# A change to a kernel

A Trainium2 kernel in raw Bass. Each change is traced through the code before it is run; then its result is given, and at the end why.

## The inputs

From the reference program:

~~~python
kernel_name = 'mk_gnn_resnorm_d4_gnn_r32_1283e8'
~~~

The reference program's inputs, by name, type and shape:

~~~text
x: float32 [50000, 128]
src: int32 [25000]
dst: int32 [25000]
edge_attr_16: float32 [25000, 16]
edge_type_8: int32 [25000]
edge_weight: float32 [25000]
edge_weight1: float32 [25000, 1]
L0_gnn_Wl0: float32 [128, 128]
L0_gnn_bl0: float32 [128]
L0_gnn_Wr0: float32 [128, 128]
L0_gnn_Wl1: float32 [128, 128]
L0_gnn_bl1: float32 [128]
L0_gnn_Wr1: float32 [128, 128]
L0_gnn_Wl2: float32 [128, 128]
L0_gnn_bl2: float32 [128]
L0_gnn_Wr2: float32 [128, 128]
L1_gnn_bond_W: float32 [16, 128]
L1_gnn_bond_b: float32 [128]
L1_gnn_eps: float32 [1]
L1_gnn_W1: float32 [128, 256]
L1_gnn_b1: float32 [256]
L1_gnn_W2: float32 [256, 128]
L1_gnn_b2: float32 [128]
L2_gnn_t: float32 [128]
L2_gnn_W1: float32 [128, 128]
L2_gnn_b1: float32 [128]
L2_gnn_g1: float32 [128]
L2_gnn_be1: float32 [128]
L2_gnn_W2: float32 [128, 128]
L2_gnn_b2: float32 [128]
L2_gnn_g2: float32 [128]
L2_gnn_be2: float32 [128]
L2_gnn_Wt: float32 [128, 128]
L2_gnn_bt: float32 [128]
L3_gnn_W1: float32 [8, 128, 128]
L3_gnn_loop_w1: float32 [128, 128]
L3_gnn_b1: float32 [128]
L3_gnn_W2: float32 [8, 128, 128]
L3_gnn_loop_w2: float32 [128, 128]
L3_gnn_b2: float32 [128]
~~~

## The kernel

This version passes the check below. Parts that the changes do not touch are left out, as marked.

~~~python
from contextlib import ExitStack
import concourse.bass as bass
from concourse import mybir
F32 = mybir.dt.float32
F16 = mybir.dt.float16
I32 = mybir.dt.int32
U16 = mybir.dt.uint16
ALU = mybir.AluOpType
ACT = mybir.ActivationFunctionType
AX = mybir.AxisListType
P = 128
N, E, D = 50000, 25000, 128
# ... lines 13 to 18 left out
PAIR = 2 * HALF
# ... lines 20 to 22 left out
NPAIR = -(-N // PAIR)
NHALF = 2 * NPAIR
BLOCKS = PAIR // P
# ... lines 26 to 37 left out
SAGE, GIN, GCN, RGCN = "sage", "gin", "gcn", "rgcn"
class Round:
    def __init__(self, kind, layer, source, out, res=None, relu=False, norm=False):
        self.kind, self.layer, self.source, self.out = kind, layer, source, out
# ... lines 42 to 44 left out
        self.semaphore, self.base = semaphore, base
class StepSemaphores:
    PAIRS = ("loaded", "put", "feature_stored", "residual", "scaled_stored", "dinv_loaded")
    NAMES = ("taken", "high", "low", "every", "out", "feature", "rows", "rows_copied", "turned", "turn_copied", "agg",
             "bn", "var", "std", "rstd", "moved", "normed", "copied", "turned_edges", "masked_done", "masked_used",
             "hidden_made", "hidden_done", "scaled", "emb_done", "emb_used", "gelu_done", "weighed_edges",
             "gain_step", "gained", "bn2", "var2", "std2", "rstd2", "moved2", "normed2", "sum_made")
    def __init__(self, shared, totals, part, rel):
# ... lines 53 to 58 left out
        rows, last, gin, gcn, two = part == 0, part >= 2, part == 3, part >= 4, part == 5
        self.loaded, self.stored = pair("loaded", 16 * NPAIR), pair("put", 16 * NPAIR)
# ... lines 61 to 67 left out
        self.rows_copied = one("rows_copied", NHALF)
# ... lines 69 to 71 left out
        self.feature_stored = pair("feature_stored", 16 * NPAIR, not last or two)
        self.scaled_stored = pair("scaled_stored", 16 * NPAIR, gin)
        self.scaled = one("scaled", NPAIR, gin or part == 4)
        self.dinv_loaded = pair("dinv_loaded", 16 * NPAIR, gcn)
        self.gain_step, self.gained = one("gain_step", NPAIR, gcn), one("gained", NPAIR, gcn)
        self.bn2, self.var2, self.std2 = one("bn2", NPAIR, two), one("var2", NPAIR, two), one("std2", NPAIR, two)
        self.rstd2, self.moved2, self.normed2 = one("rstd2", NPAIR, two), one("moved2", NPAIR, two), one("normed2", NPAIR, two)
        self.sum_made = one("sum_made", NHALF, two)
# ... lines 80 to 85 left out
        self.res_loaded = pair("residual", 16 * NPAIR, last and part != 4)
        self.bn_done = one("bn", NHALF, last)
        self.var_done = one("var", NPAIR, last)
        self.std_done = one("std", NPAIR, last)
        self.rstd_done = one("rstd", NPAIR, last)
        self.moved = one("moved", NPAIR, last)
        self.normed = one("normed", NPAIR, last)
# ... lines 93 to 100 left out
ROUNDS = [
    Round(SAGE, 0, "x", "s1", relu=True),
    Round(SAGE, 1, "s1", "s2", relu=True),
    Round(SAGE, 2, "s2", "x1", res="x", norm=True),
# ... lines 105 to 107 left out
    Round(RGCN, 1, "x3", "s1", relu=True),
    Round(RGCN, 2, "s1", "out", res="x3", norm=True),
]
NROUNDS = len(ROUNDS)
def part_of(rd):
    return {(SAGE, 0): 0, (SAGE, 1): 1, (SAGE, 2): 2, (RGCN, 1): 1, (RGCN, 2): 2, (GIN, 0): 3, (GCN, 1): 4, (GCN, 2): 5}[rd.kind, rd.layer]
def build_gnn(nc, A, out_ap, rounds=ROUNDS):
    ctx = ExitStack()
    with ctx:
# ... lines 117 to 145 left out
        res_in = sb("res_in", [P, BLOCKS, D])
# ... lines 147 to 173 left out
        bt = sb("bt", [P, D])
        col_i = h_t[:, 0, :].bitcast(I32)
        lane_i = agg_t[:, 0, 0:2 * P].bitcast(I32)
        odd_i = agg_t[:, 1, 0:2 * NPAIR + 2].bitcast(I32)
# ... lines 178 to 188 left out
        dst_i = flat(res_in[:, 0:2, :])[:, 0:TILES].bitcast(I32)
        etype_f = flat(o[:, 2:4, :])[:, 0:TILES]
        etype_i = flat(res_in[:, 2:4, :])[:, 0:TILES].bitcast(I32)
        dst_rows = res_in[0:HT, 4:6, :].bitcast(I32)
        before, diag = (edge_v[:, k, :] for k in range(2))
# ... lines 194 to 197 left out
        tile_no, odd_f = flat(v[:, 2:4, :])[:, 0:TILES], flat(v[:, 4:6, :])[:, 0:2 * NPAIR + 2]
        chosen, mirror = t_rep[0:NHALF, 0:NHALF + 1], bt[:, :]
# ... lines 200 to 256 left out
        per_batch = [BATCH + (rd.kind in (GIN, RGCN)) for rd in rounds]
        landed_before = [TURNS * sum(per_batch[:r]) for r in range(len(rounds))]
        def round_weights(rd):
            def rep(name):
                return A[name].partition_broadcast(P)
            if rd.kind == GIN:
# ... lines 263 to 267 left out
            if rd.kind == GCN:
                k = rd.layer
                out = [(w[:, 0, :], A[f"L2_gnn_W{k}"]), (bias[:, :], rep(f"L2_gnn_b{k}")),
                       (gain[:, :], rep(f"L2_gnn_g{k}")), (shift[:, :], rep(f"L2_gnn_be{k}"))]
                if k == 1:
                    out += [(w[:, 1, :], A["L2_gnn_Wt"]), (t_col[:, :], A["L2_gnn_t"].rearrange("(p o) -> p o", o=1)),
                            (bt[:, :], rep("L2_gnn_bt"))]
                return out
            k = rd.layer
# ... lines 277 to 289 left out
        S = [StepSemaphores(shared, totals, part_of(rd), rd.kind == RGCN) for rd in rounds]
        weights_in = sem("weights_in")
        weights_of = [16 * len(round_weights(rd)) if rd.kind != SAGE else 0 for rd in rounds]
# ... lines 293 to 296 left out
        def is_last(it):
            return isinstance(it, int) and it == NPAIR - 1
        def exists(it):
            return not isinstance(it, int) or 0 <= it < NPAIR
# ... lines 301 to 327 left out
        def half_of(it, a):
            return (0 if isinstance(it, int) and it == NPAIR - 1 else it * (-PAIR) + TOP) + a * HALF
# ... lines 330 to 339 left out
        def wait(eng, counted, value):
            if not isinstance(value, int) or value > 0:
                eng.wait_ge(counted.semaphore, value + counted.base)
        def run_steps(eng, step, end=NPAIR - 1, begin=2, extra=1):
            for it in range(begin):
                step(it)
            with eng.Fori(begin, end) as it:
                step(it)
            for it in range(end, NPAIR + extra):
                step(it)
        def all_stored(eng, r):
            for counted_ in S[r].stored + (S[r].scaled_stored if rounds[r].kind == GIN else []) + (
                    S[r].feature_stored if part_of(rounds[r]) == 5 else []):
                wait(eng, counted_, 16 * NPAIR)
# ... lines 354 to 367 left out
        def batch_list(eng, kind, pair):
            end, begin = packed(words[0:1, bass.ds(pair * 2 - 1, 2)], kind)
            return batch_in_word(eng, begin), batch_in_word(eng, end)
# ... lines 371 to 379 left out
        def _(sp):
# ... lines 381 to 393 left out
            sp.wait_ge(types_ready, 1)
            sp.dma_start(type_dram.rearrange("b (j e) -> (b j) e", e=P).rearrange("(q t) e -> t q e", q=2), type_rows
                         ).then_inc(types_stored, 16)
            def sage(r, rd, k):
                q = S[r]
                features = feature[0 if k == 1 else 1]
                source_rows, res_rows = dram["x" if k in (1, 2) else rd.source], dram[rd.res or "x"]
                def load(it, a):
                    if not exists(it):
                        return
                    wait(sp, q.out_done if k else q.turned, it * 2 + (a - 1))
                    if k in (1, 2):
                        sp.dma_start(half_buf(h_in, a), half_block(features, it, a)).then_inc(q.loaded[a].semaphore, 16)
                    else:
                        sp.dma_start(half_buf(h_in, a), half_rows(source_rows, it, a)).then_inc(q.loaded[a].semaphore, 16)
                    if k >= 4:
# ... lines 410 to 422 stand in the diff
                        return
                    for a in range(2):
                        if isinstance(it, int) and it == NPAIR - 1:
                            wait(sp, q.scaled_stored[a], 16 * it)
                    wait(sp, q.scaled, it + 1)
                    for a in range(2):
                        sp.dma_start(half_rows(dram["s1"], it, a), half_buf(u, a)).then_inc(q.scaled_stored[a].semaphore, 16)
                def store_feature(it, a):
                    if exists(it):
                        wait(sp, q.feature_done, it * 2 + (a + 1))
                        sp.dma_start(half_block(feature[k], it, a), half_buf(u, a)).then_inc(q.feature_stored[a].semaphore, 16)
                def next_weights():
                    if r + 1 == len(rounds) or rounds[r + 1].kind == SAGE:
                        return
                    wait(sp, q.rows_done, NHALF)
                    if k == 4:
                        wait(sp, q.gained, NPAIR)
                    for dst_ap, src_ap in round_weights(rounds[r + 1]):
                        sp.dma_start(dst_ap, src_ap).then_inc(R[r + 1].weights_in, 16)
                def store_turned(it, a):
                    if exists(it):
                        wait(sp, q.turn_copied, it * 2 + (a + 1))
                        sp.dma_start(half_block(feature[0], it, a), turned_rows[a]
                                     ).then_inc(q.feature_stored[a].semaphore, 16)
                def store_table(it, a):
                    if not exists(it):
                        return
                    if isinstance(it, int) and it == NPAIR - 1 and a == 0:
                        next_weights()
                    if isinstance(it, int) and it == NPAIR - 1:
                        for a_ in range(2):
                            wait(sp, q.stored[a_], 16 * it)
                    wait(sp, q.rows_copied, it * 2 + (a + 1))
                    sp.dma_start(half_rows(dram[rd.out], it, a), half_buf(o, a)).then_inc(q.stored[a].semaphore, 16)
                def store_rows(it):
                    if not exists(it):
                        return
                    if isinstance(it, int) and it == NPAIR - 1:
                        next_weights()
                    for a in range(2):
                        if isinstance(it, int) and it == NPAIR - 1:
                            wait(sp, q.stored[a], 16 * it)
                    wait(sp, q.scaled if k == 4 else q.normed2 if k == 5 else q.normed, it + 1)
                    for a in range(2):
                        sp.dma_start(half_rows(dram[rd.out], it, a), half_buf(o, a)).then_inc(q.stored[a].semaphore, 16)
                def step(it):
                    load(it + 1, 0)
                    if k == 3:
                        residual(it, 0)
                        load(it + 1, 1)
                        residual(it, 1)
                        store_scaled(it - 2)
                        store_rows(it - 1)
# ... lines 476 to 489 stand in the diff
                        store_table(it - 1, 0)
                    elif k == 1:
                        store_feature(it, 0)
                        store_table(it - 1, 1)
                    load(it + 1, 1)
                    if k == 0:
                        store_feature(it, 0)
                        store_table(it - 1, 1)
                    elif k == 1:
                        store_feature(it, 1)
                        store_table(it, 0)
                    else:
                        store_rows(it - 1)
                if k >= 4:
                    sp.wait_ge(dinv_stored, 16)
                load(0, 0)
                load(0, 1)
                if r == 1:
                    for dst_ap, src_ap in bond_weights:
                        sp.dma_start(dst_ap, src_ap).then_inc(bond_in, 16)
# ... lines 510 to 516 stand in the diff
                    for a in range(2):
                        wait(sp, q.feature_stored[a], 16 * NPAIR)
            for dst_ap, src_ap in sage_weights:
                sp.dma_start(dst_ap, src_ap).then_inc(sage_weights_in, 16)
            for r, rd in enumerate(rounds):
                s = R[r]
                if r:
                    all_stored(sp, r - 1)
                if rd.kind == SAGE:
                    sage(r, rd, rd.layer)
                    continue
                sage(r, rd, part_of(rd))
            all_stored(sp, len(rounds) - 1)
        @block.gpsimd
        def _(pool):
            nc.gpsimd.iota(col_i[:, :], pattern=[[1, ROWS], [ROWS, P]], base=0, channel_multiplier=0).then_inc(iotas, 1)
            nc.gpsimd.iota(lane_i[:, :], pattern=[[1, 2 * P]], base=0, channel_multiplier=0).then_inc(iotas, 1)
            nc.gpsimd.iota(odd_i[:, :], pattern=[[2, NPAIR + 1], [4, 2]], base=-1, channel_multiplier=0).then_inc(iotas, 1)
            nc.gpsimd.iota(row_i[:, :], pattern=[[0, 1]], base=0, channel_multiplier=1).then_inc(iotas, 1)
            nc.gpsimd.iota(base_i[:, :], pattern=[[-PAIR, NPAIR], [HALF, 2]], base=TOP,
# ... lines 537 to 613 left out
            for r, rd in enumerate(rounds):
                s = R[r]
                src_d = dram[rd.source]
                if rd.kind == GIN:
# ... lines 618 to 621 left out
                sage(r, src_d, int(rd.kind == RGCN), ew if rd.kind == GCN else inv_e)
        @block.scalar
        def _(act):
            PT = mybir.EngineType.Activation
            act.wait_ge(lists_in, 16)
            act.wait_ge(sage_weights_in, 16 * len(sage_weights))
            def sage(r, k, rel):
# ... lines 629 to 633 left out
                def batch(e):
                    if k == 3:
                        wait_apart(act, q.weighed, e + 1)
                        nc.scalar.activation(msg[:, bass.ds(e * BATCH, BATCH), 0:D], edge_v[:, :, :], ACT.Copy
# ... lines 638 to 642 left out
                    if rel:
                        for part, (j0, j1) in enumerate(QUARTERS):
                            wait_apart(act, q.masked_used, e * (2 * REL) + (REL * (part + 2)))
                            nc.scalar.activation(
                                msg[:, bass.ds(e * BATCH + j0, j1 - j0), 0:D],
                                related[part][:, 0:(j1 - j0) * D].rearrange("p (j d) -> p j d", d=D), ACT.Copy
                                ).then_inc(q.hi_done.semaphore, 1)
                        return
                    nc.scalar.activation(msg[:, bass.ds(e * BATCH, BATCH), 0:D],
                                         raw[:, bass.ds((e % RING) * BATCH, BATCH), :], ACT.Copy).then_inc(q.hi_done.semaphore, 1)
# ... lines 653 to 661 left out
                def turn_copy(it, a):
# ... lines 663 to 666 left out
                    nc.scalar.activation(h_t[:, a, :], p_tr[:, :], ACT.Copy).then_inc(q.turn_copied.semaphore, 1)
                def sums_out(it, a):
# ... lines 669 to 672 left out
                    nc.scalar.activation(agg_t[:, a, :], p_agg[:, a, :], ACT.Copy).then_inc(q.feature_done.semaphore, 1)
# ... lines 674 to 692 left out
                def table_out(it, a):
# ... lines 694 to 697 left out
                    nc.scalar.activation(half_buf(o, a), (p_dense if rel else p_wide)[:, a, :], ACT.Copy).then_inc(q.rows_copied.semaphore, 1)
# ... lines 699 to 703 left out
                def normalise(it, halves=(0, 1)):
                    if not exists(it):
                        return
                    if halves[0] == 0:
                        wait(act, q.moved, it + 1)
                        for a in range(2):
                            wait(act, q.stored[a], it * 16)
                        if k == 3:
                            wait(act, q.scaled, it)
                        act.sem_inc(passed, 1)
                    for b in range(ROWS * halves[0], ROWS * (halves[-1] + 1)):
                        last = nc.scalar.activation(o[:, b, :], tile_ap(v_ring, (it % 2) * BLOCKS + b), ACT.Identity,
                                                    bias=nmr[0][:, b:b + 1], scale=rstd[0][:, b:b + 1])
                    if halves[-1] == 1:
                        last.then_inc(q.normed.semaphore, 1)
                def relu_out(it, a):
                    if exists(it):
                        wait_apart(act, q.rows_done, it * 2 + (a + 1))
                        nc.scalar.activation(flat(v_ring[:, bass.ds((it % 2) * BLOCKS + 4 * a, 4), :]), p_dense[:, a, :], ACT.Relu
                                             ).then_inc(q.rows_copied.semaphore, 1)
                def normalise_rows(it):
# ... lines 725 to 731 stand in the diff
                                                    bias=nmr[0][:, b:b + 1], scale=rstd[0][:, b:b + 1])
                    last.then_inc(q.normed.semaphore, 1)
                def scale_rows(it):
                    if not exists(it):
                        return
                    wait(act, q.gained, it + 1)
                    for a in range(2):
# ... lines 739 to 745 stand in the diff
                    if exists(it):
                        wait(act, q.var2, it + 1)
                        nc.scalar.activation(std[1][:, :], mv[1][:, :, 1:2].rearrange("p b o -> p (b o)"), ACT.Sqrt,
                                             bias=eps_col[:, 0:1]).then_inc(q.std2.semaphore, 1)
                def rows_turned(it, a):
                    if exists(it):
                        wait(act, q.turned, it * 2 + (a + 1))
                        wait(act, q.feature_stored[a], it * 16)
                        nc.scalar.activation(turned_rows[a], p_tr[:, :], ACT.Copy).then_inc(q.turn_copied.semaphore, 1)
                def second_normalise(it):
                    if not exists(it):
                        return
                    wait(act, q.moved2, it + 1)
                    wait(act, q.turned, it * 2)
                    for a in range(2):
                        wait(act, q.stored[a], it * 16)
                    for b in range(BLOCKS):
                        last = nc.scalar.activation(o[:, b, :], total[:, b, :], ACT.Identity,
                                                    bias=nmr[1][:, b:b + 1], scale=rstd[1][:, b:b + 1])
                    last.then_inc(q.normed2.semaphore, 1)
# ... lines 766 to 780 stand in the diff
                        relu_out(it - 1, 1)
                        second_normalise(it - 3)
                        rows_turned(it - 4, 1)
                        deviation(it - 1)
                        relu_out(it, 0)
                        rows_turned(it - 3, 0)
                        normalise_rows(it - 1)
                        second_deviation(it - 2)
                        return
                    if k == 0:
                        turn_copy(it, 1)
                        feature_out(it, 0)
                        table_out(it - 1, 1)
                        turn_copy(it + 1, 0)
                        feature_out(it, 1)
                        table_out(it, 0)
                    elif k == 1:
# ... lines 798 to 803 left out
                        hidden(it, 0)
                        deviation(it - 1)
                        sums_out(it + 1, 0)
                        normalise(it - 1, (0,))
                        hidden(it, 1)
                        normalise(it - 1, (1,))
                    else:
                        feature_out(it, 1)
                        deviation(it - 1)
                        feature_out(it + 1, 0)
                        normalise(it - 1)
                if k == 3:
                    gelu(0)
                early_batches(act, PT, batch)
                if k == 0:
                    turn_copy(0, 0)
                elif k == 3:
# ... lines 821 to 827 stand in the diff
                    sage(r, rd.layer, False)
                    if rd.layer == 2:
                        act.wait_ge(deg_ready, 1)
                        nc.scalar.activation(dinv[:, :], dinv[:, :], ACT.Sqrt).then_inc(deg_root, 1)
                    continue
                act.wait_ge(s.weights_in, weights_of[r] + s.weights_before)
                sage(r, part_of(rd), rd.kind == RGCN)
        @block.tensor
        def _(pe):
            PT = mybir.EngineType.PE
            pe.wait_ge(prep_to_pe, 1)
            for q in range(4):
                last = nc.tensor.transpose(p_tr[0:NHALF, q * NHALF:(q + 1) * NHALF],
                                           touch[0:HT, q, :], ident[0:HT, 0:HT])
            last.then_inc(pe_prep, 1)
            pe.wait_ge(prep_to_pe, 2)
            nc.tensor.matmul(p_edge[0:NHALF + 1, 0:1], before[0:NHALF, 0:NHALF + 1], n_items[0:NHALF, 0:1],
# ... lines 845 to 872 left out
            def sage(r, k, rel):
# ... lines 874 to 984 left out
                def biased_rows(it, a):
                    if not exists(it):
                        return
                    wait(pe, q.rows_copied, it * 2 + (a - 1))
# ... lines 989 to 995 left out
                def layer_rows(it, a):
                    if not exists(it):
                        return
                    wait(pe, q.rows_copied, it * 2 + (a - 1))
# ... lines 1000 to 1005 left out
                def residual_sum(it, a):
                    if not exists(it):
                        return
                    wait(pe, q.gained, it)
                    nc.tensor.matmul(p_wide[:, a, :], ones_half, shift_parts, start=True, stop=True, skip_group_check=True)
                    wait(pe, q.res_loaded[a], it * 16 + 16)
                    nc.tensor.matmul(p_wide[:, a, :], ident[:, :], half_buf(res_in, a), start=False, stop=True,
                                     skip_group_check=True).then_inc(q.sum_made.semaphore, 1)
# ... lines 1014 to 1021 left out
                def rows(it, a):
# ... lines 1023 to 1025 left out
                    wait(pe, q.rows_copied, it * 2 + (a - 1))
# ... lines 1027 to 1033 left out
                def step(it):
                    if exists(it + 1):
                        if k == 3:
                            these, (now, after) = odd_list(pe, PT, it * 2 + 1)
                        elif rel:
                            (e0, e1, e2), (now, after) = later_list(pe, PT, it * 2 + 1)
                            these = e1, e2
                        else:
                            now, after = pair_list(pe, PT, it * 2 + 1)[0]
                    elif exists(it):
                        now = single_list(pe, PT, it * 2 + 1)
                    if k == 3:
                        if exists(it + 1):
                            each_batch(pe, *these, batch)
                        if exists(it):
                            first_half(it, 1, now)
                        hidden(it, 0)
                        biased_rows(it - 1, 1)
                        if exists(it + 1):
                            wait_apart(pe, q.lo_done, these[1])
                            first_half(it + 1, 0, after)
# ... lines 1055 to 1057 left out
                    if k >= 4:
                        if exists(it):
                            first_half(it, 1, now)
# ... lines 1061 to 1065 left out
                        if exists(it + 1):
                            first_half(it + 1, 0, after)
# ... lines 1068 to 1071 left out
                    if exists(it):
                        first_half(it, 1, now)
# ... lines 1074 to 1078 left out
                    if exists(it + 1):
                        if rel:
                            wait_apart(pe, q.lo_done, these[0] * 2)
                        first_half(it + 1, 0, after)
# ... lines 1083 to 1100 left out
                run_steps(pe, step, begin=3 if k >= 4 else 2, extra=3 if k == 5 else 2 if k == 4 else 1)
            for r, rd in enumerate(rounds):
                s = R[r]
                if rd.kind == SAGE:
                    sage(r, rd.layer, False)
                    continue
                pe.wait_ge(s.weights_in, weights_of[r] + s.weights_before)
                if rd.kind == GCN and rd.layer == 1:
# ... lines 1109 to 1111 left out
                sage(r, part_of(rd), rd.kind == RGCN)
        @block.vector
        def _(dve):
            PT = mybir.EngineType.DVE
# ... lines 1116 to 1141 left out
            V.tensor_scalar(mirror, colf[:, :], rowf[:, 0:1], float(P - 1), ALU.add, ALU.is_equal)
# ... lines 1143 to 1149 left out
            link(V.tensor_scalar(last_tile, last_tile, 1.0, None, ALU.add))
            link(V.tensor_tensor(last_tile, last_tile, col[0][:, :], ALU.mult))
            link(V.tensor_scalar(last_tile, last_tile, -1.0, None, ALU.add))
# ... lines 1153 to 1162 left out
            link(V.tensor_tensor(low, low, rows, ALU.add))
# ... lines 1164 to 1166 left out
            for q in range(2):
                V.tensor_scalar(col[q][0:HT, :], rowf[0:HT, :], -1.0, float(2 * P - q * HT), ALU.mult, ALU.add)
                V.tensor_scalar(col[2 + q][0:HT, :], rowf[0:HT, :], float(1 + q * HT), None, ALU.add)
                V.tensor_scalar(high, basef[0:HT, :], t_max[:, q:q + 1], None, ALU.is_le)
                link(V.tensor_scalar(both, basef[0:HT, :], float(HALF - 1), t_min[:, q:q + 1], ALU.add, ALU.is_ge))
# ... lines 1172 to 1181 left out
            link(V.tensor_scalar(first, near, -1.0, float(2 * P), ALU.mult, ALU.add))
            link(V.tensor_tensor(first, first, some, ALU.mult))
            link(V.tensor_scalar(first, first, float(TILES - EVERY), None, ALU.min))
            link(V.tensor_scalar(last1, first, float(EVERY), None, ALU.add))
            link(V.tensor_tensor(last1, last1, far, ALU.max))
            link(V.scalar_tensor_tensor(out=some, in0=last1, scalar=float(-EVERY), in1=first,
                                        op0=ALU.add, op1=ALU.subtract))
            link(V.tensor_scalar(o[g, 1, 0:GROUPS], colf[g, 0:GROUPS], float(GROUP), some, ALU.mult, ALU.is_lt))
            link(V.tensor_reduce(n_items[g, :], o[g, 1, 0:GROUPS], AX.X, ALU.add))
            link(V.tensor_scalar(some, n_items[g, :], float(-GROUP), float(TILES - EVERY), ALU.mult, ALU.add))
            link(V.tensor_tensor(first, first, some, ALU.min))
            link(V.tensor_scalar(last1, n_items[g, :], float(GROUP), float(EVERY), ALU.mult, ALU.add))
            link(V.tensor_tensor(last1, last1, first, ALU.add))
# ... lines 1195 to 1199 left out
            link(V.scalar_tensor_tensor(out=seen, in0=seen, scalar=-0.5 * AHEAD * BATCH, in1=p_wide[g, 0, g],
                                        op0=ALU.mult, op1=ALU.add))
            link(V.tensor_reduce(needed, seen, AX.X, ALU.max))
            link(V.tensor_scalar(o[g, 1, 0:BATCHES], colf[g, 0:BATCHES], float(BATCH), needed, ALU.mult, ALU.is_lt))
            link(V.tensor_reduce(n_batches[g, :], o[g, 1, 0:BATCHES], AX.X, ALU.add))
            link(V.tensor_scalar(some, rowf[g, :], 1.0 / 3.0, 0.5, ALU.mult, ALU.add))
# ... lines 1206 to 1215 left out
            link(V.tensor_tensor(list2_f[g, 1:2], list2_f[g, 1:2], first, ALU.add))
# ... lines 1217 to 1220 left out
            for q in range(2):
                V.tensor_scalar(tile_col[q], rowf[0:HT, :], float(q * HT), None, ALU.add)
# ... lines 1223 to 1225 left out
            def runs(out, flags, source):
# ... lines 1227 to 1232 left out
                link(V.tensor_tensor_scan(out, flags, run_ones, 0.0, ALU.mult, ALU.add))
# ... lines 1234 to 1255 left out
            link(V.tensor_tensor(at_first, at_first, at_last, ALU.add))
            dve.wait_ge(pe_prep, 6)
            link(V.tensor_tensor(at_first, at_first, in_tile, ALU.add))
            link(V.tensor_scalar(at_first, at_first, -1.0, 1.0, ALU.add, ALU.max))
# ... lines 1260 to 1262 left out
            def sage_round(r, k, rel):
                q, rounds_s = S[r], R[r]
                def embedded_sum(e):
                    wait_apart(dve, q.batch_in, e + 1)
                    for part, (j0, j1) in enumerate(QUARTERS):
                        wait_apart(dve, q.emb_done, 2 * e + (part + 1))
                        V.tensor_tensor(
                            edge_v[:, j0:j1, :], raw[:, bass.ds((e % RING) * BATCH + j0, j1 - j0), :],
                            embedded[part][:, 0:(j1 - j0) * D].rearrange("p (j d) -> p j d", d=D), ALU.add
# ... lines 1272 to 1312 left out
                def first_onehots(it, a, t0):
                    if k:
                        wait(dve, q.out_done, it * 2 + (a - 1))
                    elif rel:
                        wait(dve, q.turned, it * 2 + (a - 1))
                    for j in range(EVERY):
                        last = compare(it, a, EVERY * a + j, (t0 + j).with_bounds(min_val=0, max_val=TILES - 1))
                    last.then_inc(q.every_ready.semaphore, 1)
# ... lines 1321 to 1328 left out
                def next_items(it):
                    if not exists(it + 1):
                        if exists(it):
                            more_onehots(it, 1, single_list(dve, PT, it * 2 + 1))
                        return None, None, None
                    if rel or k == 3:
                        these, (now, after) = odd_list(dve, PT, it * 2 + 1)
                        each_batch(dve, *these, batch)
                        ahead = None
                    elif exists(it + 2):
                        (e0, e1, e2), (now, after) = later_list(dve, PT, it * 2 + 1)
                        if is_zero(it):
                            each_batch(dve, e0, e1, batch)
                        ahead = (e1, e2)
                    else:
                        now, after = pair_list(dve, PT, it * 2 + 1)[0]
                        ahead = None
                    more_onehots(it, 1, now)
                    return after[:3], after[3], ahead
                def onehots(it, these):
                    first_onehots(it, 0, these[0])
                    more_onehots(it, 0, these)
                def batches_ahead(these):
                    if these:
                        each_batch(dve, *these, batch)
# ... lines 1354 to 1359 left out
                def degrees(it, a):
                    if k != 2 or rel or not exists(it):
                        return
                    wait_apart(dve, q.out_done, it * 2 + (a + 1))
                    V.tensor_reduce(deg[:, bass.ds(it * BLOCKS + 4 * a, 4)],
                                    p_dense[:, a, 0:16].rearrange("p (b c) -> p b c", c=4)[:, :, 0:3], AX.X, ALU.add)
                def add(it, a):
                    if k < 2 or not exists(it):
                        return
                    wait(dve, q.rows_done, it * 2 + (a + 1))
                    wait(dve, q.res_loaded[a], it * 16 + 16)
                    if a == 0:
                        wait(dve, q.normed, it - 1)
                    V.tensor_tensor(v_ring[:, bass.ds((it % 2) * BLOCKS + 4 * a, 4), :],
                                    (p_dense if rel or k == 3 else p_wide)[:, a, :].rearrange("p (b d) -> p b d", d=D),
                                    res_in[:, 4 * a:4 * a + 4, :], ALU.add).then_inc(q.rows_copied.semaphore, 1)
                def statistics(it, a):
                    if k < 2 or not exists(it):
                        return
                    wait_apart(dve, q.rows_copied, it * 2 + (a + 1))
                    for b in range(4 * a, 4 * a + 4):
                        last = V.bn_stats(stats[0][:, b, :], tile_ap(v_ring, (it % 2) * BLOCKS + b))
                    last.then_inc(q.bn_done.semaphore, 1)
                    if a == 1:
                        wait_apart(dve, q.bn_done, it * 2 + 2)
                        for b in range(BLOCKS):
                            last = V.bn_aggr(mv[0][:, b, :], stats[0][:, b, :])
                        last.then_inc(q.var_done.semaphore, 1)
                def scale_and_move(it):
                    if k < 2 or not exists(it):
                        return
                    wait(dve, q.std_done, it + 1)
                    wait(dve, q.normed, it)
                    V.reciprocal(rstd[0][:, :], std[0][:, :]).then_inc(q.rstd_done.semaphore, 1)
                    wait(dve, q.rstd_done, it + 1)
                    V.scalar_tensor_tensor(out=nmr[0][:, :], in0=mv[0][:, :, 0:1].rearrange("p b o -> p (b o)"),
                                           scalar=-1.0, in1=rstd[0][:, :], op0=ALU.mult, op1=ALU.mult
                                           ).then_inc(q.moved.semaphore, 1)
                def scaled_sums(it, a):
                    if not exists(it):
                        return
                    wait(dve, q.out_done, it * 2 + (a + 1))
                    wait(dve, q.dinv_loaded[a], it * 16 + 16)
                    wait(dve, q.rows_done, it * 2 + (a - 1))
                    V.tensor_tensor(agg_t[:, a, :], p_agg[:, a, :], dinv_row[:, a, :], ALU.mult
                                    ).then_inc(q.feature_done.semaphore, 1)
                def wide(row):
                    return row[:, :].unsqueeze(1).to_broadcast([P, BLOCKS, D])
                def gain_and_shift(it):
                    if not exists(it):
                        return
                    wait(dve, q.normed, it + 1)
# ... lines 1412 to 1418 stand in the diff
                        return
                    wait(dve, q.gain_step, it + 1)
                    wait(dve, q.sum_made, it * 2 + 2)
                    wait(dve, q.normed2, it)
                    V.tensor_tensor(total[:, :, :], u[:, :, :], p_wide[:, :, :].rearrange("p a (b d) -> p (a b) d", d=D),
                                    ALU.add).then_inc(q.gained.semaphore, 1)
                    wait_apart(dve, q.gained, it + 1)
                    for b in range(BLOCKS):
                        last = V.bn_stats(stats[1][:, b, :], total[:, b, :])
                    last.then_inc(q.bn2.semaphore, 1)
                    wait_apart(dve, q.bn2, it + 1)
                    for b in range(BLOCKS):
                        last = V.bn_aggr(mv[1][:, b, :], stats[1][:, b, :])
                    last.then_inc(q.var2.semaphore, 1)
                def second_scale_and_move(it):
                    if not exists(it):
                        return
                    wait(dve, q.std2, it + 1)
                    wait(dve, q.normed2, it)
                    V.reciprocal(rstd[1][:, :], std[1][:, :]).then_inc(q.rstd2.semaphore, 1)
                    wait(dve, q.rstd2, it + 1)
# ... lines 1440 to 1456 stand in the diff
                    now, after, ahead = next_items(it)
                    if now:
                        onehots(it + 1, now)
                    scaled_sums(it, 1)
                    statistics(it - 1, 0)
                    statistics(it - 1, 1)
                    gain_and_shift(it - 2)
                    scale_and_move(it - 1)
                    total_and_statistics(it - 2)
                    if now:
                        first_onehots(it + 1, 1, after)
                    scaled_sums(it + 1, 0)
                    second_scale_and_move(it - 2)
                    batches_ahead(ahead)
                def scale_rows(it):
                    if not exists(it):
                        return
                    wait(dve, q.normed, it + 1)
                    for a in range(2):
                        wait(dve, q.scaled_stored[a], it * 16)
                    V.tensor_tensor(u[:, :, :], o[:, :, :],
                                    dinv[:, bass.ds(it * BLOCKS, BLOCKS)].unsqueeze(2).to_broadcast([P, BLOCKS, D]),
                                    ALU.mult).then_inc(q.scaled.semaphore, 1)
                def gin_step(it):
                    now, after, ahead = next_items(it)
                    if now:
                        onehots(it + 1, now)
                    add(it - 1, 1)
                    statistics(it - 1, 1)
                    scale_rows(it - 2)
                    if now:
                        first_onehots(it + 1, 1, after)
# ... lines 1489 to 1500 stand in the diff
                        return
                    now, after, ahead = next_items(it)
                    sums(it, 0)
                    degrees(it, 0)
                    if now:
                        onehots(it + 1, now)
                    scale_and_move(it - 1)
                    add(it, 0)
                    statistics(it, 0)
                    sums(it, 1)
                    degrees(it, 1)
                    if now:
                        first_onehots(it + 1, 1, after)
                    add(it, 1)
                    statistics(it, 1)
                    batches_ahead(ahead)
                if r:
                    wait(dve, S[r - 1].out_done, NHALF)
                now, after = pair_list(dve, PT, 0)[0]
                first_onehots(0, 0, now[0])
                first_onehots(0, 1, after[0])
# ... lines 1522 to 1526 left out
                more_onehots(0, 0, now)
                if k >= 4:
                    scaled_sums(0, 0)
                run_steps(dve, step, begin=3 if k >= 3 else 2, extra=2 if k >= 4 else 1)
                if k == 3:
                    scale_rows(NPAIR - 1)
            def exact_parts(row, parts):
# ... lines 1534 to 1539 left out
                for m in (1, 2):
                    link(V.scalar_tensor_tensor(out=part_rest, in0=part_half[m], scalar=ident[0:3, m:m + 1],
                                                in1=part_rest, op0=ALU.mult, op1=ALU.add))
                for b in range(ROWS):
                    link(V.tensor_copy(parts[:, b * D:(b + 1) * D], part_rest))
            def round_constants(k):
                V.memset(ones_half, 1.0)
                exact_parts(bias, bias_parts)
                if k == 3:
                    link(V.tensor_scalar(one_eps[:, :], one_eps[:, :], 1.0, None, ALU.add))
# ... lines 1550 to 1557 left out
                else:
                    V.tensor_scalar(t_rep[:, :], ones[:, :], t_col[:, 0:1], None, ALU.mult).then_inc(const_pe, 1)
                    dve.wait_ge(const_used, 1)
                    link(V.tensor_tensor(bt[:, :], bt[:, :], p_wide[:, 0, 0:D], ALU.add))
                    link(V.tensor_scalar(bt[:, :], bt[:, :], 0.0, None, ALU.max))
                    link(V.tensor_tensor(bt[:, :], bt[:, :], shift[:, :], ALU.add))
                V.drain().then_inc(constants, 1)
            for r, rd in enumerate(rounds):
                s = R[r]
                if rd.kind == SAGE:
                    sage_round(r, rd.layer, False)
                    if rd.layer < 2:
                        continue
                    link(V.tensor_scalar(deg[:, :], deg[:, :], 2.0, None, ALU.add))
# ... lines 1572 to 1580 left out
                if rd.kind != RGCN:
                    round_constants(part_of(rd))
                sage_round(r, part_of(rd), rd.kind == RGCN)
# ... lines 1584 to 1616 left out
~~~

## The check

Each version is built for the chip and then run in the instruction-level simulator with its race detector on. The run must end, and the outputs must be finite and agree with the reference within bounds. A version can fail by a data race, a semaphore race, a deadlock, NaN or inf, wrong values, a read of memory that it has not written, or a refusal by the build. The simulator fills memory that was never written with NaN and refuses most reads of bytes that still belong to an earlier tile.

## Change 1, to the kernel above

~~~diff
--- before.py
+++ after.py
@@ -410,13 +410,13 @@
                         wait(sp, q.feature_done, it * 2 + (a - 1))
                         sp.dma_start(dinv_row[:, a, :], dinv_dram[bass.ds(it * 2 + a, 1), :].partition_broadcast(P)
                                      ).then_inc(q.dinv_loaded[a].semaphore, 16)
-                    if k == 2:
+                    if k == 2 and rd.kind == RGCN:
                         wait(sp, q.rows_copied, it * 2 + (a - 1))
                         sp.dma_start(half_buf(res_in, a), half_rows(res_rows, it, a)).then_inc(q.res_loaded[a].semaphore, 16)
                 def residual(it, a):
                     if not exists(it):
                         return
-                    wait(sp, q.rows_copied if k == 3 else q.sum_made, it * 2 + (a - 1))
+                    wait(sp, q.sum_made if k == 5 else q.rows_copied, it * 2 + (a - 1))
                     sp.dma_start(half_buf(res_in, a), half_rows(res_rows, it, a)).then_inc(q.res_loaded[a].semaphore, 16)
                 def store_scaled(it):
                     if not exists(it):
@@ -476,14 +476,12 @@
                         return
                     if k >= 4:
                         load(it + 1, 1)
-                        if k == 4:
-                            store_rows(it - 2)
-                            return
                         store_rows(it - 3)
-                        residual(it - 1, 0)
-                        residual(it - 1, 1)
-                        store_turned(it - 4, 1)
-                        store_turned(it - 3, 0)
+                        if k == 5:
+                            residual(it - 1, 0)
+                            residual(it - 1, 1)
+                            store_turned(it - 4, 1)
+                            store_turned(it - 3, 0)
                         return
                     if k == 0:
                         store_feature(it - 1, 1)
@@ -510,7 +508,7 @@
                 if k == 3:
                     sp.wait_ge(dinv_copied, 1)
                     sp.dma_start(dinv_dram, h_t[0:NHALF, 0, :]).then_inc(dinv_stored, 16)
-                run_steps(sp, step, NPAIR - 2, begin=4 if k == 5 else 3 if k == 4 else 2, extra=4 if k == 5 else 2 if k == 4 else 1)
+                run_steps(sp, step, NPAIR - 2, begin=4 if k >= 4 else 2, extra=4 if k == 5 else 3 if k == 4 else 1)
                 if k == 3:
                     store_scaled(NPAIR - 1)
                 if k < 2:
@@ -725,7 +723,7 @@
                     if not exists(it):
                         return
                     wait(act, q.moved, it + 1)
-                    wait(act, q.scaled if k == 4 else q.gained, it)
+                    wait(act, q.gained, it)
                     act.sem_inc(passed, 1)
                     for b in range(BLOCKS):
                         last = nc.scalar.activation(u[:, b, :], tile_ap(v_ring, (it % 2) * BLOCKS + b), ACT.Identity,
@@ -739,7 +737,7 @@
                         wait(act, q.stored[a], it * 16)
                     act.sem_inc(passed, 1)
                     for b in range(BLOCKS):
-                        last = nc.scalar.activation(o[:, b, :], u[:, b, :], ACT.Copy,
+                        last = nc.scalar.activation(o[:, b, :], res_in[:, b, :], ACT.Copy,
                                                     scale=dinv[:, bass.ds(it * BLOCKS + b, 1)])
                     last.then_inc(q.scaled.semaphore, 1)
                 def second_deviation(it):
@@ -766,15 +764,10 @@
                 def step(it):
                     batches(it)
                     if k == 4:
-                        if not is_last(it - 1):
-                            relu_out(it - 1, 1)
+                        relu_out(it - 1, 1)
+                        scale_rows(it - 3)
                         deviation(it - 1)
-                        if is_last(it):
-                            relu_out(it, 0)
-                            relu_out(it, 1)
-                        scale_rows(it - 2)
-                        if not is_last(it):
-                            relu_out(it, 0)
+                        relu_out(it, 0)
                         normalise_rows(it - 1)
                         return
                     if k == 5:
@@ -821,7 +814,7 @@
                     sums_out(0, 0)
                 elif k < 3:
                     feature_out(0, 0)
-                run_steps(act, step, begin=4 if k == 5 else 3 if k == 4 else 2, extra=4 if k == 5 else 2 if k == 4 else 1)
+                run_steps(act, step, begin=4 if k >= 4 else 2, extra=4 if k == 5 else 3 if k == 4 else 1)
             for r, rd in enumerate(rounds):
                 s = R[r]
                 if rd.kind == SAGE:
@@ -1412,7 +1405,8 @@
                     V.tensor_tensor(u[:, :, :], u[:, :, :], wide(gain), ALU.mult).then_inc(q.gain_step.semaphore, 1)
                     if k == 4:
                         wait(dve, q.gain_step, it + 1)
-                        V.tensor_tensor(u[:, :, :], u[:, :, :], wide(bt), ALU.add).then_inc(q.gained.semaphore, 1)
+                        wait(dve, q.scaled, it)
+                        V.tensor_tensor(res_in[:, :, :], u[:, :, :], wide(bt), ALU.add).then_inc(q.gained.semaphore, 1)
                         return
                 def total_and_statistics(it):
                     if not exists(it):
@@ -1440,17 +1434,17 @@
                     V.scalar_tensor_tensor(out=nmr[1][:, :], in0=mv[1][:, :, 0:1].rearrange("p b o -> p (b o)"),
                                            scalar=-1.0, in1=rstd[1][:, :], op0=ALU.mult, op1=ALU.mult
                                            ).then_inc(q.moved2.semaphore, 1)
-                def gcn_step(it):
+                def first_gcn_step(it):
                     now, after, ahead = next_items(it)
                     if now:
                         onehots(it + 1, now)
                     scaled_sums(it, 1)
+                    statistics(it - 1, 0)
                     statistics(it - 1, 1)
                     gain_and_shift(it - 2)
                     if now:
                         first_onehots(it + 1, 1, after)
                     scale_and_move(it - 1)
-                    statistics(it, 0)
                     scaled_sums(it + 1, 0)
                     batches_ahead(ahead)
                 def second_gcn_step(it):
@@ -1489,12 +1483,29 @@
                     scale_and_move(it - 1)
                     add(it, 0)
                     statistics(it, 0)
+                def mean_step(it):
+                    now, after, ahead = next_items(it)
+                    degrees(it, 0)
+                    if now:
+                        onehots(it + 1, now)
+                    add(it - 1, 1)
+                    statistics(it - 1, 1)
+                    degrees(it, 1)
+                    if now:
+                        first_onehots(it + 1, 1, after)
+                    scale_and_move(it - 1)
+                    add(it, 0)
+                    statistics(it, 0)
+                    batches_ahead(ahead)
                 def step(it):
+                    if k == 2 and not rel:
+                        mean_step(it)
+                        return
                     if k == 3:
                         gin_step(it)
                         return
                     if k == 4:
-                        gcn_step(it)
+                        first_gcn_step(it)
                         return
                     if k == 5:
                         second_gcn_step(it)
~~~

### Trace

1. The hunks, in order.
 - SP `load`: the `res_in` load and its `q.res_loaded[a]` increment now need `k == 2 and rd.kind == RGCN`.
 - SP `residual`: the wait becomes `q.sum_made if k == 5 else q.rows_copied`.
 - SP `step` for `k >= 4`: k = 4 now stores with `store_rows(it - 3)`; the residual and turned stores are kept for k = 5.
 - SP `run_steps`: k = 4 gets `begin=4`, `extra=3`.
 - ACT `normalise_rows`: it waits `q.gained` at `it` for both parts.
 - ACT `scale_rows`: it reads `res_in` in place of `u`.
 - ACT `step` for k = 4: new order, with `scale_rows(it - 3)`.
 - ACT `run_steps`: the same begin and extra as SP.
 - DVE `gain_and_shift`, k = 4: the second add writes `res_in`, after a wait on `q.scaled` at `it`.
 - DVE `gcn_step` becomes `first_gcn_step`; both statistics halves now belong to pair `it - 1`.
 - DVE gains `mean_step`, used for `k == 2 and not rel`; it has no `sums` calls and runs `add(it - 1, 1)` and `add(it, 0)`.

2. The load hunk. The rounds are SAGE 0, SAGE 1, SAGE 2, then GIN, GCN and RGCN ones. `part_of` gives (SAGE, 2) → 2 and (RGCN, 2) → 2. For a SAGE round the SP calls `sage(r, rd, rd.layer)`, so round 2 has k = 2 and `rd.kind == SAGE`. The new test is false there, so `load(0, 0)` and `load(0, 1)` bring `h_in` only. The question is whether another call now brings the residual for this round.

3. Candidate: `residual(it, a)`, whose wait was rewritten to allow a k other than 3 and 5. Its body would serve k = 2 with `q.rows_copied`. The callers in the printed SP `step` are these. Under `if k == 3:` there are `residual(it, 0)` and `residual(it, 1)`, followed by a return. Under `if k >= 4:`, inside the new `if k == 5:`, there are `residual(it - 1, 0)` and `residual(it - 1, 1)`, followed by a return.
 For k = 2 the step runs `load(it + 1, 0)`, skips `if k == 0` and `elif k == 1`, runs `load(it + 1, 1)`, and reaches `else: store_rows(it - 1)`. The lines from the end of the diff hunk at 489 to the bond weights at 509 are all printed, and none of them calls `residual`. The prologue `load(0, 0)`, `load(0, 1)` does not either. No printed SP line increments `q.res_loaded` in round 2.

4. Could another engine do it? The pool, ACT and PE parts are partly left out, but the diff does not touch those lines. In the passing version the SP made the whole count, 16 per pair and half, which is the total 16 * NPAIR given to `pair("residual", 16 * NPAIR, last and part != 4)`. A second incrementer elsewhere would have broken that total, so the unseen lines are not expected to supply it.

5. Who waits for it? `mean_step(0)` on the vector queue runs `next_items(0)`, `degrees(0, 0)`, `onehots(1, now)`, and `add(-1, 1)`, `statistics(-1, 1)`, which return on `exists`. Then come `degrees(0, 1)`, `first_onehots(1, 1, after)`, `scale_and_move(-1)`, which returns, and `add(0, 0)`. In `add` the early return is `if k < 2 or not exists(it)`; k = 2 and pair 0 exists. The queue meets `wait(dve, q.rows_done, 1)` and then `wait(dve, q.res_loaded[0], 0 * 16 + 16)`, that is, 16 plus the base.
 The base covers the increments of earlier rounds; rounds 0 and 1 have parts 0 and 1, for which `last` is false. The semaphore therefore stands 16 short. The vector queue is in order, so nothing behind this wait runs.

6. Could a later round's increments release it, if the semaphore is shared? GIN in round 3 does call `residual`. Before that round the SP runs `all_stored(sp, 2)`, which waits 16 * NPAIR on `q.stored`. Earlier still, inside round 2, SP step 1 calls `store_rows(0)`, which waits `q.normed` at 1. `q.normed` comes from ACT `normalise(0)`, which waits `q.moved` at 1. `q.moved` comes from DVE `scale_and_move(0)`, which lies in `mean_step(1)`, behind the blocked `add(0, 0)`. The circle closes: SP waits on ACT, ACT on DVE, and DVE on an increment that SP has no instruction to make before that wait.

7. Could some fault come sooner? Rounds 0 and 1 take the old `step` path on DVE, the old loads on SP (`k == 2` was false already), and unchanged ACT steps. In round 2, up to `add(0, 0)`, the only differences are the missing `sums(0, 0)` and `sums(0, 1)`. The body of `sums` is left out, so whether it does anything for a SAGE round is not shown. ACT runs `feature_out` in this round, which suggests the evacuation is not the vector engine's. `degrees` waits `q.out_done` before it reads `p_dense`. Nothing printed there gives an earlier race.

8. The k = 4 changes, briefly. `gain_and_shift(it)` writes `res_in` after `wait(dve, q.scaled, it)`, so ACT has finished reading pair `it - 1`. `scale_rows(it)` reads it after `q.gained` at `it + 1`. `normalise_rows(it)` overwrites `u` after `q.gained` at `it`, and `q.gained` now marks the add that reads `u`. The operands are SBUF on both engines, which is legal. The last trips: ACT `extra=3` ends at it = NPAIR + 2, so `scale_rows(NPAIR - 1)` runs, and SP `store_rows(it - 3)` reaches NPAIR - 1 as well. These close.
 `first_gcn_step` does both statistics of `it - 1`, and `relu_out(it - 1, 1)` in the same ACT trip feeds the second. That also holds together, with DVE `extra=2` reaching `gain_and_shift(NPAIR - 1)`.

9. RGCN layer 2 keeps its load through the new test, with `rel` true and the old DVE step, so it is unaffected. The build has no type or space reason to refuse: no buffer is added, and every operand named already exists.

10. Weighing. The missing residual load for SAGE layer 2 leaves `wait(dve, q.res_loaded[a], it * 16 + 16)` with no increment on any schedule, and it is met in pair 0 of round 2, before the rounds where k = 4 matters. The forecast is a hang at that wait, with SP, ACT and PE blocked behind it. The main doubt is the unseen lines, which the diff does not alter.

Verdict before the run: it deadlocks (chance of passing: 3 in 100).

### Result

The version deadlocked.

~~~text
DeadlockException: Deadlock detected!
simulate(): machine quiescent with 15 timeline(s) still parked — deadlock:
  Core 0: DVE waits for SP, SP waits for ACT, ACT waits for DVE.
  The program has branches, so an instruction said to be still to come may never run.
  Core 0: DVE is stuck at I-25672 (TensorTensor, kernel.py:1366): residual0 (Sem170) is 0 and must be >= 16. SP I-438 (DMACopy, kernel.py:420) would add 16, but comes 37 instructions after I-357, where SP is stuck; 16 more instructions would add to it.
  Core 0: SP is stuck at I-357 (DMACopy, kernel.py:467): normed (Sem143) is 0 and must be >= 1. ACT I-7733 (Activation, kernel.py:713) would add 1, but comes 11 instructions after I-7720, where ACT is stuck; 23 more instructions would add to it.
  Core 0: ACT is stuck at I-7720 (Activation, kernel.py:700): var (Sem139) is 0 and must be >= 1. DVE I-25892 (BNStatsAggregate, ker
~~~

## Trying a fix

Steps 2 to 6 found this fault: `residual0` (Sem170) at 0 where DVE needs 16 is `add(0, 0)` of the third SAGE round, SP's `normed` and ACT's `var` complete the cycle, and the message is cut there. The repair is to call `residual` from SP's `step` in that round.

~~~diff
--- before.py
+++ after.py
@@ -468,4 +468,10 @@
                 def step(it):
                     load(it + 1, 0)
+                    if k == 2 and rd.kind == SAGE:
+                        residual(it, 0)
+                        load(it + 1, 1)
+                        residual(it, 1)
+                        store_rows(it - 1)
+                        return
                     if k == 3:
                         residual(it, 0)
~~~

Each pair gets one residual load per half. `residual(it, 1)` waits for `add(it - 1, 1)`, which `mean_step(it)` runs before `add(it, 0)`, so the `h_in` loads of pair `it + 1` no longer wait on the deferred add. The count is again 16 * NPAIR, and RGCN keeps its own load. The new risk is `load(it + 1, 1)` running earlier against left-out TensorE reads, or a fault in the changed k = 4 round that now shows. A pass is more likely. Chance of passing: 80 in 100.

The patched version passed the check.

The pass confirms that `add` was starved of its residual and that the rest of the change, the k = 4 round included, holds in the simulator; the patched version was not run on a chip. The patch cures the fault and keeps the whole change. It gives up a prefetch: `residual(it, a)` is queued in SP step `it`, where the kernel loaded that half one step ahead. No other printed place needs mending.

## Why change 1 failed

The rule that decides the case is that an increment queued behind a wait that needs it can never arrive; it comes from the code and the message. Before the change, the plain `if k == 2:` in `load` covered both rounds of part 2, so each half's residual DMA and its increment were queued before the store that waits for the normalised rows.

A chip would hang too (not run): the Trainium skill's page on debugging hangs lists unsatisfiable semaphore waits among kernel-level causes.

The trace in hindsight. One sentence of step 7 is false: up to `add(0, 0)` the missing `sums` calls are not the only difference, since `mean_step` also moves `degrees(0, 1)` and `first_onehots(1, 1, after)` ahead of `add(0, 0)`, where the old `step` ran them after it. The run still stopped at `add(0, 0)`, so the forecast was not harmed. Steps 2, 3 and 5 decided it. Step 6 gave the circle of SP, ACT and DVE; it named ACT's wait on `q.moved`, while ACT parked sooner, on `var`, which depends on the same blocked queue. The first run settles two doubts: no unseen line supplied the increment (step 4), and the base was 0 (step 5). Steps 4 and 7 leaned partly on left-out lines, the latter on the unseen body of `sums`. Step 8's k = 4 changes were not reached in the failing run; the patched version reached them and passed.

To carry over. When a guard on a load with a semaphore increment is narrowed, list every round that met the old guard. For each one that still waits for the count, find a remaining call that makes the increment, and check that no wait queued ahead of that call on its own engine depends on it, directly or through other engines.
